# First full version of the fused involution and mixture-of-experts block, written as five hand-synchronised engine streams with software-pipelined tiles

A Trainium2 kernel in raw Bass, reviewed for correctness before it was run.

## The reference

~~~python
import numpy as np
import jax
import jax.numpy as jnp
def _softmax(x, axis=-1):
    return jax.nn.softmax(x, axis=axis)
def _gelu(x):
    return jax.nn.gelu(x, approximate=True)
def _silu(x):
    return jax.nn.silu(x)
def _sigmoid(x):
    return jax.nn.sigmoid(x)
def _layernorm(x, axis=-1, eps=1e-05):
    m = jnp.mean(x, axis=axis, keepdims=True)
    v = jnp.var(x, axis=axis, keepdims=True)
    return (x - m) / jnp.sqrt(v + eps)
def _scatter_add(tgt, idx, src, axis=0):
    return tgt.at[idx].add(src)
def _segment_sum(src, seg, n):
    return jax.ops.segment_sum(src, seg, n)
kernel_name = 'mk_metaformer_d1_conv_nchw256_r2_8085ef'
def setup_inputs(seed: int=0):
    np.random.seed(seed)
    _w = jnp.asarray
    def _rec_inputs():
        import jax
        import jax.numpy as jnp
        _gk = jax.random.key(seed)
        x = -0.0005153 + 1.001 * jax.random.normal(jax.random.fold_in(_gk, 1), (4, 128, 56, 56), jnp.float32)
        return x
    x = _rec_inputs()
    def _L0_conv_setup():
        import jax, jax.numpy as jnp
        import numpy as np
        B, C, G, K, S, P, R = (4, 128, 16, 7, 1, 3, 4)
        H = W = 56
        key = jax.random.key(seed)
        k1, k2, k3 = jax.random.split(key, 3)
        x = jax.random.normal(k1, (B, C, H, W), jnp.float32)
        reduce_w = jax.random.normal(k2, (C // R, C), jnp.float32) * 0.05
        reduce_b = jnp.zeros((C // R,), jnp.float32)
        span_w = jax.random.normal(k3, (K * K * G, C // R), jnp.float32) * 0.05
        span_b = jnp.zeros((K * K * G,), jnp.float32)
        return {'x': x, 'reduce_w': reduce_w, 'reduce_b': reduce_b, 'span_w': span_w, 'span_b': span_b}
    _L0_conv_all = _L0_conv_setup()
    _L0_conv_in = {k: v for k, v in _L0_conv_all.items() if k in ('reduce_w', 'reduce_b', 'span_w', 'span_b')}
    del _L0_conv_all
    def _L0_ffn_setup():
        import jax, jax.numpy as jnp
        import numpy as np
        N_EXPERTS = 8
        TOP_K = 2
        key = jax.random.key(seed)
        ks = jax.random.split(key, 5)
        B, T, C, E, H = (8, 1024, 128, 8, 341)
        scale = 1.0 / np.sqrt(C)
        return {'x': jax.random.normal(ks[0], (B, T, C), dtype=jnp.float32), 'router_w': jax.random.normal(ks[1], (E, C), dtype=jnp.float32) * scale, 'w1': jax.random.normal(ks[2], (E, H, C), dtype=jnp.float32) * scale, 'w2': jax.random.normal(ks[3], (E, C, H), dtype=jnp.float32) * (1.0 / np.sqrt(H)), 'w3': jax.random.normal(ks[4], (E, H, C), dtype=jnp.float32) * scale}
    _L0_ffn_all = _L0_ffn_setup()
    _L0_ffn_in = {k: v for k, v in _L0_ffn_all.items() if k in ('router_w', 'w1', 'w2', 'w3')}
    del _L0_ffn_all
    return {'x': x, 'L0_conv_reduce_w': _L0_conv_in['reduce_w'], 'L0_conv_reduce_b': _L0_conv_in['reduce_b'], 'L0_conv_span_w': _L0_conv_in['span_w'], 'L0_conv_span_b': _L0_conv_in['span_b'], 'L0_ffn_router_w': _L0_ffn_in['router_w'], 'L0_ffn_w1': _L0_ffn_in['w1'], 'L0_ffn_w2': _L0_ffn_in['w2'], 'L0_ffn_w3': _L0_ffn_in['w3']}
def reference(x, L0_conv_reduce_w, L0_conv_reduce_b, L0_conv_span_w, L0_conv_span_b, L0_ffn_router_w, L0_ffn_w1, L0_ffn_w2, L0_ffn_w3):
    import jax
    import jax.numpy as jnp
    def _L0_conv_ref(x, reduce_w, reduce_b, span_w, span_b):
        import jax, jax.numpy as jnp
        import numpy as np
        B, C, G, K, S, P, R = (4, 128, 16, 7, 1, 3, 4)
        H = W = 56
        b, c, h_in, w_in = x.shape
        Ho = (h_in + 2 * P - K) // S + 1
        Wo = (w_in + 2 * P - K) // S + 1
        patches = jax.lax.conv_general_dilated_patches(x, (K, K), (S, S), [(P, P), (P, P)])
        patches = patches.reshape(b, G, c // G, K * K, Ho, Wo)
        if S > 1:
            xk = jax.lax.reduce_window(x, 0.0, jax.lax.add, (1, 1, S, S), (1, 1, S, S), 'VALID') / (S * S)
        else:
            xk = x
        h = jnp.einsum('bchw,oc->bohw', xk, reduce_w) + reduce_b[None, :, None, None]
        kern = jnp.einsum('bchw,oc->bohw', h, span_w) + span_b[None, :, None, None]
        kern = kern.reshape(b, G, 1, K * K, Ho, Wo)
        out = (kern * patches).sum(axis=3)
        return out.reshape(b, c, Ho, Wo)
    def _L0_ffn_ref(x, router_w, w1, w2, w3):
        import jax, jax.numpy as jnp
        import numpy as np
        N_EXPERTS = 8
        TOP_K = 2
        B, T, C = x.shape
        flat = x.reshape(-1, C)
        logits = flat @ router_w.T
        probs = jax.nn.softmax(logits, axis=-1)
        topk_probs, topk_idx = jax.lax.top_k(probs, TOP_K)
        topk_probs = topk_probs / (jnp.sum(topk_probs, axis=-1, keepdims=True) + 1e-09)
        onehot = jax.nn.one_hot(topk_idx, N_EXPERTS, dtype=flat.dtype)
        gates = jnp.einsum('nk,nke->ne', topk_probs, onehot)
        h1 = jnp.einsum('nc,ehc->neh', flat, w1)
        h3 = jnp.einsum('nc,ehc->neh', flat, w3)
        h = jax.nn.silu(h1) * h3
        y = jnp.einsum('neh,ech->nec', h, w2)
        out = jnp.einsum('ne,nec->nc', gates, y)
        return out.reshape(B, T, C)
    def _gn(v, G=32, eps=1e-05):
        B_, C_, H_, W_ = v.shape
        g = v.reshape(B_, G, C_ // G, H_, W_)
        m = jnp.mean(g, axis=(2, 3, 4), keepdims=True)
        s = jnp.var(g, axis=(2, 3, 4), keepdims=True)
        return ((g - m) / jnp.sqrt(s + eps)).reshape(v.shape)
    def _ln_c(v, eps=1e-06):
        m = jnp.mean(v, axis=1, keepdims=True)
        s = jnp.var(v, axis=1, keepdims=True)
        return (v - m) / jnp.sqrt(s + eps)
    def _ln_t(v, eps=1e-05):
        m = jnp.mean(v, axis=-1, keepdims=True)
        s = jnp.var(v, axis=-1, keepdims=True)
        return (v - m) / jnp.sqrt(s + eps)
    def _to_tokens(v):
        B_, C_, H_, W_ = v.shape
        return v.reshape(B_, C_, H_ * W_).transpose(0, 2, 1)
    def _from_tokens(t, like):
        B_, C_, H_, W_ = like.shape
        return t.transpose(0, 2, 1).reshape(B_, C_, H_, W_)
    x = x + _L0_conv_ref(_ln_c(x), L0_conv_reduce_w, L0_conv_reduce_b, L0_conv_span_w, L0_conv_span_b)
    t = _to_tokens(x)
    t = t + _L0_ffn_ref(_ln_t(t), L0_ffn_router_w, L0_ffn_w1, L0_ffn_w2, L0_ffn_w3)
    x = _from_tokens(t, x)
    return x
_drawn_inputs = setup_inputs
def setup_inputs(seed=0):
    import zlib
    import numpy as np
    out = dict(_drawn_inputs(seed))
    spreads = {'L0_conv_reduce_b': (0.0, 0.1), 'L0_conv_span_b': (0.0, 0.1)}
    factors = {}
    for name, (base, spread) in spreads.items():
        noise = np.random.default_rng([zlib.crc32(name.encode()), seed]).standard_normal(out[name].shape)
        drawn = base * np.exp(spread * noise) if base else spread * noise
        out[name] = jnp.asarray(drawn.astype(out[name].dtype))
    for name, factor in factors.items():
        out[name] = (out[name] * factor).astype(out[name].dtype)
    return out
~~~

## The kernel

A first version; none has passed the check yet.

The kernel runs the whole block over 28 tiles of 8 image rows. Channel norm runs four tiles ahead, the 7x7 involution two ahead, token norm and routing one ahead, and the last expert's tail one behind. Each tile is cut into 24 steps, so that one hidden chunk of an expert and one pair of involution taps share a step on TensorE, while VectorE, ScalarE and GpSimd consume the results. The `span`, `w1`/`w3` and gate `select` products use float32r hi/lo splits for near-fp32 accuracy. All ordering comes from counting semaphores that never reset, with wait values computed from the tile number.

~~~python
from contextlib import ExitStack
import concourse.bass as bass
from concourse import mybir
F32 = mybir.dt.float32
F32R = mybir.dt.float32r
U32 = mybir.dt.uint32
ALU = mybir.AluOpType
ACT = mybir.ActivationFunctionType
AX = mybir.AxisListType.X
B, C, H, W = 4, 128, 56, 56
GROUPS, KS, PAD, RED = 16, 7, 3, 32
EXPERTS, HID = 8, 341
LN_C_EPS, LN_T_EPS, GATE_EPS = 1e-6, 1e-5, 1e-9
ROWS = 8
N = ROWS * W
SUBS, SUB = 4, N // 4
PER_IMG = H // ROWS
TILES = B * PER_IMG
PW = W + 2 * PAD
IMG = (H + 2 * PAD) * PW
CPE = 3
HC = -(-HID // CPE)
CH = EXPERTS * CPE
PAIRS = [(dy * PW + dx, 1) for dy in range(KS) for dx in (0, 2, 4)] + [(dy * PW + 6, PW) for dy in (0, 2, 4)]
SINGLE = 6 * PW + 6
TAPS = len(PAIRS) + 1
TAP_ORDER = [(dy * KS + dx + i) for dy in range(KS) for dx in (0, 2, 4) for i in (0, 1)] + [
    (dy + i) * KS + 6 for dy in (0, 2, 4) for i in (0, 1)] + [KS * KS - 1]
BY_VECTOR = (5, 10, 15, 20)
BY_POOL = [u for u in range(2, TAPS - 1) if u not in BY_VECTOR]
POOL_OPS = len(BY_POOL) + 1
PRING = 3
STEPS = CH
UNITS_AT = {s: [] for s in range(STEPS)}
_u = 0
for _s in range(1, STEPS):
    for _ in range(2 if _s in (9, 17) else 1):
        UNITS_AT[_s].append(_u)
        _u += 1
assert _u == TAPS
LAG = 2
BANK_AT = {s: [] for s in range(STEPS)}
BANK_AT[0].append(("conv", "h"))
BANK_AT[3].append(("ln2", "x1_t"))
BANK_AT[4].append(("ln1", "x_t"))
BANK_AT[10].append(("ln2", "xn2"))
BANK_AT[12].append(("ln2", "logits"))
BANK_AT[12].append(("ln1", "xn"))
for _e in range(EXPERTS):
    BANK_AT[CPE * _e + 2].append(("ffn", f"gate{_e}"))
BANK_AT[23].append(("ln2", "gates_t"))
AHEAD = {"ln1": 4, "conv": 2, "ln2": 1, "ffn": 0, "tail": -1}
def bodies():
    out = []
    for t in range(-4, TILES + 1):
        stages = tuple(s for s, a in AHEAD.items() if 0 <= t + a < TILES)
        first = t == 0 or t + AHEAD["conv"] == 0 or t + AHEAD["ln2"] == 0 or t + AHEAD["ln1"] == 0
        if out and out[-1][2] == stages and not out[-1][3] and not first:
            out[-1][1] = t + 1
        else:
            out.append([t, t + 1, stages, first])
    return [(a, b, s) for a, b, s, _ in out]
def bank_uses(stages):
    return [name for s in range(STEPS) for stage, name in BANK_AT[s] if stage in stages]
def build(nc, x, w_red, b_red, w_span, router, w1, w3, w2, ident, select, iota, out):
    with ExitStack() as ctx:
        def sb(name, shape, dt=F32):
            return ctx.enter_context(nc.sbuf_tensor(name, shape, dt))
        def psum(name, shape):
            return ctx.enter_context(nc.psum_tensor(name, shape, F32))
        def sem(name):
            return ctx.enter_context(nc.semaphore(name))
        kern_ps = psum("kern_ps", [C, 2, 2, 512])
        h1_ps = psum("h1_ps", [C, 512])
        h3_ps = psum("h3_ps", [C, 512])
        y_ps = psum("y_ps", [C, 512])
        bank = psum("bank", [C, 512])
        w1_hi, w1_lo = sb("w1_hi", [C, CH * HC], F32R), sb("w1_lo", [C, CH * HC], F32R)
        w3_hi, w3_lo = sb("w3_hi", [C, CH * HC], F32R), sb("w3_lo", [C, CH * HC], F32R)
        w2_sb = sb("w2_sb", [HC, CH, C])
        span = sb("span", [98, KS * KS * C], F32R)
        red_sb = sb("red_sb", [C, 3 * RED])
        bred_sb = sb("bred_sb", [3 * RED, 1])
        router_sb = sb("router_sb", [C, EXPERTS])
        ident_sb = sb("ident_sb", [C, C])
        select_raw = sb("select_raw", [40, EXPERTS * C])
        select_sb = sb("select_sb", [40, EXPERTS * C], F32R)
        iota_sb = sb("iota_sb", [SUB, SUBS, EXPERTS])
        minus_half = sb("minus_half", [SUB, SUBS])
        euler = sb("euler", [SUB, SUBS * EXPERTS])
        xn = sb("xn", [C, 2 * IMG])
        x_ln = sb("x_ln", [C, N])
        x_res = sb("x_res", [C, N])
        h_stack = sb("h_stack", [98, N], F32R)
        h_full = sb("h_full", [2 * RED, N])
        prod = sb("prod", [C, PRING, 2 * N])
        prod_v = sb("prod_v", [C, 2 * N])
        acc_p = sb("acc_p", [C, 2 * N])
        acc_v = sb("acc_v", [C, 2 * N])
        single = sb("single", [C, N])
        tok = {k: sb(f"tok_{k}", [SUB, SUBS, C]) for k in ("ln1", "ln2")}
        stats = {k: sb(f"stats_{k}", [SUB, SUBS, 6]) for k in ("ln1", "ln2")}
        mv = {k: sb(f"mv_{k}", [SUB, SUBS, 2]) for k in ("ln1", "ln2")}
        veps = {k: sb(f"veps_{k}", [SUB, SUBS]) for k in ("ln1", "ln2")}
        rstd = {k: sb(f"rstd_{k}", [SUB, SUBS]) for k in ("ln1", "ln2")}
        shift = {k: sb(f"shift_{k}", [SUB, SUBS]) for k in ("ln1", "ln2")}
        logits = sb("logits", [SUB, SUBS, EXPERTS])
        lmax = sb("lmax", [SUB, SUBS])
        ldiff = sb("ldiff", [SUB, SUBS, EXPERTS])
        lexp = sb("lexp", [SUB, SUBS, EXPERTS])
        lsum = sb("lsum", [SUB, SUBS])
        rsum = sb("rsum", [SUB, SUBS])
        probs = sb("probs", [SUB, SUBS, EXPERTS])
        top = sb("top", [SUB, SUBS, EXPERTS])
        top_at = sb("top_at", [SUB, SUBS, EXPERTS], U32)
        top_atf = sb("top_atf", [SUB, SUBS, 2])
        gden = sb("gden", [SUB, SUBS])
        grec = sb("grec", [SUB, SUBS])
        gtop = sb("gtop", [SUB, SUBS, 2])
        hot0 = sb("hot0", [SUB, SUBS, EXPERTS])
        hot1 = sb("hot1", [SUB, SUBS, EXPERTS])
        gates = sb("gates", [SUB, SUBS, 40])
        gate_t = sb("gate_t", [40, N], F32R)
        gate_f = sb("gate_f", [40, N])
        x1 = sb("x1", [C, N])
        x1_res = sb("x1_res", [C, N])
        xn2 = sb("xn2", [C, N])
        xf_hi, xf_lo = sb("xf_hi", [C, N], F32R), sb("xf_lo", [C, N], F32R)
        silu = sb("silu", [HC, 2, N])
        hid = sb("hid", [HC, 3, N])
        gate_b = sb("gate_b", [C, 2, N])
        gy = sb("gy", [C, 2, N])
        y_acc = sb("y_acc", [C, N])
        y_out = sb("y_out", [C, N])
        s_const = sem("s_const")
        s_stage = sem("s_stage")
        s_piece_hi = sem("s_piece_hi")
        s_piece_lo = sem("s_piece_lo")
        s_piece_b = sem("s_piece_b")
        s_set = sem("s_set")
        s_setp = sem("s_setp")
        s_sel = sem("s_sel")
        s_bank = sem("s_bank")
        s_bank_out = sem("s_bank_out")
        s_x_ln = sem("s_x_ln")
        s_x_res = sem("s_x_res")
        s_ln = {k: sem(f"s_{k}_v") for k in ("ln1", "ln2")}
        s_rstd = {k: sem(f"s_{k}_rstd") for k in ("ln1", "ln2")}
        s_tok = {k: sem(f"s_{k}_tok") for k in ("ln1", "ln2")}
        s_h_lo = sem("s_h_lo")
        s_kern = sem("s_kern")
        s_prod = sem("s_prod")
        s_accv = sem("s_accv")
        s_accp = sem("s_accp")
        s_x1 = sem("s_x1")
        s_x1_res = sem("s_x1_res")
        s_rt = sem("s_rt")
        s_exp = sem("s_exp")
        s_gate_lo = sem("s_gate_lo")
        s_xf_hi = sem("s_xf_hi")
        s_xf_lo = sem("s_xf_lo")
        s_h1 = sem("s_h1")
        s_silu = sem("s_silu")
        s_h3 = sem("s_h3")
        s_hid = sem("s_hid")
        s_w2 = sem("s_w2")
        s_gy = sem("s_gy")
        s_y = sem("s_y")
        s_out = sem("s_out")
        RT = 17
        NCONST = 8
        span_pieces = [("span", i) for i in range(KS)]
        w_pieces = [(w, i) for w in ("w1", "w3") for i in range(4)]
        PIECES = span_pieces + w_pieces
        WCOLS = CH * HC // 4
        SCOLS = KS * C
        def after(eng, s, per, tile, k):
            v = tile * per + k
            if not isinstance(v, int) or v > 0:
                eng.wait_ge(s, v)
        def run(eng, body):
            base = 0
            for first, end, stages in bodies():
                uses = len(bank_uses(stages))
                if end - first == 1:
                    body(first, stages, base)
                else:
                    with eng.Fori(first, end) as t:
                        body(t, stages, (t - first) * uses + base)
                base += uses * (end - first)
        def bank_count(stages, base, name):
            return base + bank_uses(stages).index(name) + 1
        def xn_at(tile):
            return ((tile // PER_IMG) % 2) * IMG + (tile % PER_IMG) * (ROWS * PW)
        def window(start, pair_step=None):
            pdim = list(xn[:, 0:1].ap[0])
            dims = ([[pair_step, 2]] if pair_step else []) + [[PW, ROWS], [1, W]]
            return bass.AP(tensor=xn[:, 0:1].tensor, offset=start, ap=[pdim] + dims)
        def rows(ap):
            return ap.rearrange("p (r w) -> p r w", w=W)
        def pair_rows(ap):
            return ap.rearrange("p (i r w) -> p i r w", i=2, w=W)
        block = ctx.enter_context(nc.Block())
        @block.sync
        def _(sp):
            for dst, src in ((ident_sb[:], ident), (red_sb[:], w_red), (bred_sb[:], b_red), (router_sb[:], router),
                             (select_raw[:], select), (iota_sb[:].rearrange("p a b -> p (a b)"), iota)):
                sp.dma_start(dst, src).then_inc(s_const, 16)
            for i, (kind, k) in enumerate(PIECES):
                if i >= PRING:
                    sp.wait_ge(s_piece_lo, i - PRING + 1)
                if i - PRING in range(len(span_pieces)):
                    sp.wait_ge(s_piece_b, i - PRING + 1)
                if kind == "span":
                    sp.dma_start(prod[0:98, i % PRING, 0:SCOLS], w_span[:, k * SCOLS:(k + 1) * SCOLS]).then_inc(s_stage, 16)
                else:
                    src = (w1 if kind == "w1" else w3)[:, k * WCOLS:(k + 1) * WCOLS]
                    sp.dma_start(prod[:, i % PRING, 0:WCOLS], src).then_inc(s_stage, 16)
            sp.dma_start(w2_sb[:].rearrange("p a b -> p (a b)"), w2).then_inc(s_const, 16)
            def body(t, stages, base):
                if "ln1" in stages:
                    after(sp, s_tok["ln1"], 1, t + AHEAD["ln1"], 0)
                    sp.dma_start(x_ln[:], x[:, bass.ds((t + AHEAD["ln1"]) * N, N)]).then_inc(s_x_ln, 16)
                if "conv" in stages:
                    after(sp, s_accp, POOL_OPS, t + AHEAD["conv"], 0)
                    sp.dma_start(x_res[:], x[:, bass.ds((t + AHEAD["conv"]) * N, N)]).then_inc(s_x_res, 16)
                if "tail" in stages:
                    after(sp, s_y, EXPERTS, t - 1, EXPERTS)
                    sp.dma_start(out[:, bass.ds((t - 1) * N, N)], y_out[:]).then_inc(s_out, 16)
            run(sp, body)
            sp.wait_ge(s_out, 16 * TILES)
        @block.tensor
        def _(pe):
            mm = nc.tensor.matmul
            def body(t, stages, base):
                f, c = t, t + AHEAD["conv"]
                used = [0]
                def take_bank():
                    v = base + used[0]
                    if not isinstance(v, int) or v > 0:
                        pe.wait_ge(s_bank_out, v)
                    used[0] += 1
                def bank_use(stage, name):
                    if name == "gates_t":
                        pe.wait_ge(s_set, 2)
                    take_bank()
                    if name == "h":
                        i = mm(bank[0:3 * RED, 0:N], red_sb[:], window(xn_at(c) + PAD * PW + PAD), start=True, stop=True)
                    elif name in ("x_t", "x1_t"):
                        if name == "x_t":
                            after(pe, s_x_ln, 16, t + AHEAD["ln1"], 16)
                        else:
                            after(pe, s_x1, 3, t + AHEAD["ln2"], 3)
                        src = x_ln if name == "x_t" else x1
                        for k in range(SUBS):
                            i = nc.tensor.transpose(bank[0:SUB, k * C:(k + 1) * C], src[:, k * SUB:(k + 1) * SUB], ident_sb[:])
                    elif name in ("xn", "xn2"):
                        after(pe, s_tok[stage], 1, t + AHEAD[stage], 1)
                        for k in range(SUBS):
                            i = nc.tensor.transpose(bank[:, k * SUB:(k + 1) * SUB], tok[stage][:, k, :], ident_sb[0:SUB, 0:SUB])
                    elif name == "logits":
                        for k in range(SUBS):
                            i = mm(bank[0:SUB, k * EXPERTS:(k + 1) * EXPERTS], xn2[:, k * SUB:(k + 1) * SUB], router_sb[:],
                                   start=True, stop=True)
                    elif name == "gates_t":
                        after(pe, s_rt, RT, t + AHEAD["ln2"], RT)
                        for k in range(SUBS):
                            i = nc.tensor.transpose(bank[0:40, k * SUB:(k + 1) * SUB], gates[:, k, :], ident_sb[0:SUB, 0:SUB])
                    else:
                        e = int(name[4:])
                        if e == 0:
                            after(pe, s_gate_lo, 1, f, 1)
                        i = mm(bank[:, 0:N], select_sb[:, e * C:(e + 1) * C], gate_t[:], start=True, stop=True)
                    i.then_inc(s_bank, 1)
                def unit(u):
                    if u == 0:
                        after(pe, s_h_lo, 1, c, 1)
                        after(pe, s_prod, TAPS, c, 0)
                    elif u >= 2:
                        after(pe, s_prod, TAPS, c, u - 1)
                    for i in range(2 if u < TAPS - 1 else 1):
                        k = 2 * u + i
                        last = mm(kern_ps[:, u % 2, i, 0:N], span[:, k * C:(k + 1) * C], h_stack[:], start=True, stop=True)
                    last.then_inc(s_kern, 1)
                def hidden(j, ps, hi, lo, done):
                    a, b = j * HC, (j + 1) * HC
                    mm(ps[0:HC, 0:N], hi[:, a:b], xf_hi[:], start=True, stop=False)
                    mm(ps[0:HC, 0:N], hi[:, a:b], xf_lo[:], start=False, stop=False)
                    mm(ps[0:HC, 0:N], lo[:, a:b], xf_hi[:], start=False, stop=True).then_inc(done, 1)
                def down(tile, j):
                    after(pe, s_hid, CH, tile, j + 1)
                    if j % CPE == 0:
                        after(pe, s_gy, EXPERTS, tile, j // CPE)
                    mm(y_ps[:, 0:N], w2_sb[:, j, :], hid[:, j % 3, :], start=j % CPE == 0,
                       stop=j % CPE == CPE - 1).then_inc(s_w2, 1)
                for j in range(STEPS):
                    if j < LAG:
                        if "tail" in stages:
                            down(f - 1, CH - LAG + j)
                    elif "ffn" in stages:
                        down(f, j - LAG)
                    if j == 0 and "conv" in stages:
                        bank_use("conv", "h")
                    if "ffn" in stages:
                        if j == 0:
                            after(pe, s_xf_lo, 1, f, 1)
                        after(pe, s_silu, CH, f, j)
                        hidden(j, h1_ps, w1_hi, w1_lo, s_h1)
                    if "conv" in stages:
                        for u in UNITS_AT[j]:
                            unit(u)
                    if "ffn" in stages:
                        after(pe, s_hid, CH, f, j)
                        hidden(j, h3_ps, w3_hi, w3_lo, s_h3)
                    for stage, name in BANK_AT[j]:
                        if stage in stages and name != "h":
                            bank_use(stage, name)
            pe.wait_ge(s_const, 16 * 7)
            pe.wait_ge(s_sel, 1)
            pe.wait_ge(s_set, 2)
            pe.wait_ge(s_setp, 2)
            pe.wait_ge(s_piece_lo, len(PIECES))
            pe.wait_ge(s_piece_b, len(span_pieces))
            run(pe, body)
        @block.scalar
        def _(act):
            act_f = nc.scalar.activation
            for i, (kind, k) in enumerate(PIECES):
                act.wait_ge(s_stage, 16 * (i + 1))
                if kind == "span":
                    dst = span[:, k * SCOLS:(k + 1) * SCOLS]
                    act_f(dst, prod[0:98, i % PRING, 0:SCOLS], ACT.Copy).then_inc(s_piece_hi, 1)
                    act.wait_ge(s_piece_lo, i + 1)
                    act_f(span[96:97, k * SCOLS:(k + 1) * SCOLS], prod[96:97, i % PRING, 0:SCOLS],
                          ACT.Copy).then_inc(s_piece_b, 1)
                else:
                    dst = (w1_hi if kind == "w1" else w3_hi)[:, k * WCOLS:(k + 1) * WCOLS]
                    act_f(dst, prod[:, i % PRING, 0:WCOLS], ACT.Copy).then_inc(s_piece_hi, 1)
            act.wait_ge(s_const, 16 * 7)
            act_f(select_sb[:], select_raw[:], ACT.Copy).then_inc(s_sel, 1)
            act.wait_ge(s_setp, 2)
            def body(t, stages, base):
                f, c = t, t + AHEAD["conv"]
                used = [0]
                def bank_use(stage, name):
                    used[0] += 1
                    act.wait_ge(s_bank, base + used[0])
                    if name == "h":
                        act_f(h_full[RED:2 * RED, :], bank[RED:2 * RED, 0:N], ACT.Identity, bias=bred_sb[RED:2 * RED, 0:1])
                        i = act_f(h_stack[0:3 * RED, :], bank[0:3 * RED, 0:N], ACT.Identity, bias=bred_sb[:, 0:1])
                    elif name in ("x_t", "x1_t"):
                        i = act_f(tok[stage][:], bank[0:SUB, :].rearrange("p (a b) -> p a b", a=SUBS), ACT.Copy)
                    elif name == "xn":
                        dst = window(xn_at(t + AHEAD["ln1"]) + PAD * PW + PAD)
                        i = act_f(dst, rows(bank[:, 0:N]), ACT.Copy)
                    elif name == "xn2":
                        after(act, s_xf_lo, 1, t + AHEAD["ln2"], 0)
                        i = act_f(xn2[:], bank[:, 0:N], ACT.Copy)
                    elif name == "logits":
                        i = act_f(logits[:], bank[0:SUB, 0:SUBS * EXPERTS].rearrange("p (a b) -> p a b", a=SUBS), ACT.Copy)
                    elif name == "gates_t":
                        act_f(gate_f[:], bank[0:40, 0:N], ACT.Copy)
                        i = act_f(gate_t[:], bank[0:40, 0:N], ACT.Copy)
                    else:
                        e = int(name[4:])
                        after(act, s_gy, EXPERTS, f, e - 1)
                        i = act_f(gate_b[:, e % 2, :], bank[:, 0:N], ACT.Copy)
                    i.then_inc(s_bank_out, 1)
                def normalise(stage, tile):
                    after(act, s_ln[stage], 4, tile, 4)
                    for k in range(SUBS):
                        i = act_f(tok[stage][:, k, :], tok[stage][:, k, :], ACT.Identity,
                                  bias=shift[stage][:, k:k + 1], scale=rstd[stage][:, k:k + 1])
                    i.then_inc(s_tok[stage], 1)
                for j in range(STEPS):
                    if j == 0 and "ffn" in stages:
                        after(act, s_h3, CH, f, 0)
                        act_f(xf_hi[:], xn2[:], ACT.Copy).then_inc(s_xf_hi, 1)
                    if j == 0 and "conv" in stages:
                        bank_use("conv", "h")
                    if "ffn" in stages:
                        after(act, s_h1, CH, f, j + 1)
                        after(act, s_hid, CH, f, j - 1)
                        act_f(silu[:, j % 2, :], h1_ps[0:HC, 0:N], ACT.Silu).then_inc(s_silu, 1)
                    for stage, name in BANK_AT[j]:
                        if stage in stages and name != "h":
                            bank_use(stage, name)
                    if j == 8 and "ln2" in stages:
                        normalise("ln2", t + AHEAD["ln2"])
                    if j == 9 and "ln1" in stages:
                        normalise("ln1", t + AHEAD["ln1"])
                    if j == STEPS - 1 and "ln2" in stages:
                        after(act, s_y, EXPERTS, t, 1)
                        act_f(x1_res[:], x1[:], ACT.Copy).then_inc(s_x1_res, 1)
            run(act, body)
        @block.vector
        def _(dve):
            v = nc.vector
            v.memset(h_stack[96:98, :].bitcast(F32), 1.0).then_inc(s_set, 1)
            v.memset(gates[:], 0.0).then_inc(s_set, 1)
            for i, (kind, k) in enumerate(PIECES):
                dve.wait_ge(s_stage, 16 * (i + 1))
                dve.wait_ge(s_piece_hi, i + 1)
                if kind == "span":
                    hi = span[64:98, k * SCOLS:(k + 1) * SCOLS]
                    v.tensor_tensor(hi, prod[64:98, i % PRING, 0:SCOLS], hi.bitcast(F32), ALU.subtract).then_inc(s_piece_lo, 1)
                else:
                    hi, lo = (w1_hi, w1_lo) if kind == "w1" else (w3_hi, w3_lo)
                    v.tensor_tensor(lo[:, k * WCOLS:(k + 1) * WCOLS], prod[:, i % PRING, 0:WCOLS],
                                    hi[:, k * WCOLS:(k + 1) * WCOLS].bitcast(F32), ALU.subtract).then_inc(s_piece_lo, 1)
            dve.wait_ge(s_piece_b, len(span_pieces))
            dve.wait_ge(s_const, 16 * 7)
            dve.wait_ge(s_set, 2)
            dve.wait_ge(s_setp, 2)
            def body(t, stages, base):
                f, c, l = t, t + AHEAD["conv"], t + AHEAD["ln2"]
                def ln(stage, k, name, eps):
                    tile = t + AHEAD[stage]
                    if k == 0:
                        dve.wait_ge(s_bank_out, bank_count(stages, base, name))
                        for q in range(SUBS):
                            i = v.bn_stats(stats[stage][:, q, :], tok[stage][:, q, :])
                    elif k == 1:
                        dve.wait_ge(s_set, 2)
                        after(dve, s_ln[stage], 4, tile, 1)
                        for q in range(SUBS):
                            i = v.bn_aggr(mv[stage][:, q, :], stats[stage][:, q, :])
                    elif k == 2:
                        after(dve, s_ln[stage], 4, tile, 2)
                        i = v.tensor_scalar(veps[stage][:], mv[stage][:, :, 1], eps, None, ALU.add)
                    else:
                        after(dve, s_rstd[stage], 1, tile, 1)
                        i = v.scalar_tensor_tensor(out=shift[stage][:], in0=mv[stage][:, :, 0], scalar=-1.0,
                                                   in1=rstd[stage][:], op0=ALU.mult, op1=ALU.mult)
                    i.then_inc(s_ln[stage], 1)
                def router_step(k):
                    if k == 0:
                        dve.wait_ge(s_bank_out, bank_count(stages, base, "logits"))
                        i = v.tensor_reduce(lmax[:], logits[:], AX, ALU.max)
                    elif k == 2:
                        after(dve, s_exp, 1, l, 1)
                        i = v.tensor_reduce(lsum[:], lexp[:], AX, ALU.add)
                    else:
                        if k in (5, 6):
                            dve.wait_ge(s_set, 2)
                        after(dve, s_rt, RT, l, k)
                    if k == 1:
                        i = v.tensor_tensor(ldiff[:], logits[:], lmax[:].unsqueeze(2).broadcast_to([SUB, SUBS, EXPERTS]), ALU.subtract)
                    elif k == 3:
                        i = v.reciprocal(rsum[:], lsum[:])
                    elif k == 4:
                        i = v.tensor_tensor(probs[:], lexp[:], rsum[:].unsqueeze(2).broadcast_to([SUB, SUBS, EXPERTS]), ALU.mult)
                    elif k == 5:
                        for q in range(SUBS):
                            i = v.max(top[:, q, :], probs[:, q, :])
                    elif k == 6:
                        for q in range(SUBS):
                            i = v.max_index(top_at[:, q, :], top[:, q, :], probs[:, q, :])
                    elif k == 7:
                        i = v.tensor_copy(top_atf[:], top_at[:, :, 0:2])
                    elif k == 8:
                        i = v.tensor_tensor(gden[:], top[:, :, 0], top[:, :, 1], ALU.add)
                    elif k == 9:
                        i = v.tensor_scalar(gden[:], gden[:], GATE_EPS, None, ALU.add)
                    elif k == 10:
                        i = v.reciprocal(grec[:], gden[:])
                    elif k == 11:
                        i = v.tensor_tensor(gtop[:], top[:, :, 0:2], grec[:].unsqueeze(2).broadcast_to([SUB, SUBS, 2]), ALU.mult)
                    elif k in (12, 13):
                        i = v.tensor_tensor((hot0, hot1)[k - 12][:], iota_sb[:],
                                            top_atf[:, :, k - 12:k - 11].broadcast_to([SUB, SUBS, EXPERTS]), ALU.is_equal)
                    elif k in (14, 15):
                        hot = (hot0, hot1)[k - 14]
                        i = v.tensor_tensor(hot[:], hot[:], gtop[:, :, k - 14:k - 13].broadcast_to([SUB, SUBS, EXPERTS]), ALU.mult)
                    elif k == 16:
                        v.tensor_tensor(gates[:, :, 0:EXPERTS], hot0[:], hot1[:], ALU.add)
                        i = v.tensor_tensor(gates[:, :, 32:32 + EXPERTS], hot0[:], hot1[:], ALU.add)
                    i.then_inc(s_rt, 1)
                def unit(u):
                    after(dve, s_kern, TAPS, c, u + 1)
                    start = xn_at(c)
                    if u == TAPS - 1:
                        g = POOL_OPS - 1
                        after(dve, s_accp, POOL_OPS, c, g - PRING + 1)
                        v.tensor_tensor(rows(prod[:, g % PRING, 0:N]), rows(kern_ps[:, u % 2, 0, 0:N]),
                                        window(start + SINGLE), ALU.mult).then_inc(s_prod, 1)
                        return
                    if u == 0:
                        dst = acc_p[:]
                    elif u == 1:
                        dst = acc_v[:]
                    elif u in BY_VECTOR:
                        dst = prod_v[:]
                        after(dve, s_accv, len(BY_VECTOR), c, BY_VECTOR.index(u))
                    else:
                        g = BY_POOL.index(u)
                        after(dve, s_accp, POOL_OPS, c, max(g - PRING + 1, 0))
                        dst = prod[:, g % PRING, :]
                    if u == 0:
                        after(dve, s_x1, 3, c, 0)
                    v.tensor_tensor(pair_rows(dst), kern_ps[:, u % 2, :, 0:N].rearrange("p i (r w) -> p i r w", w=W),
                                    window(start + PAIRS[u][0], PAIRS[u][1]), ALU.mult).then_inc(s_prod, 1)
                def own_sum(u):
                    after(dve, s_prod, TAPS, c, u + 1)
                    after(dve, s_accv, len(BY_VECTOR), c, BY_VECTOR.index(u))
                    v.tensor_tensor(acc_v[:], acc_v[:], prod_v[:], ALU.add).then_inc(s_accv, 1)
                def sum_x1(k):
                    if k == 0:
                        after(dve, s_accp, POOL_OPS, l, POOL_OPS)
                        after(dve, s_accv, len(BY_VECTOR), l, len(BY_VECTOR))
                        i = v.tensor_tensor(acc_v[:], acc_v[:], acc_p[:], ALU.add)
                    elif k == 1:
                        after(dve, s_x1, 3, l, 1)
                        after(dve, s_x1_res, 1, l, 0)
                        i = v.tensor_tensor(x1[:], acc_v[:, 0:N], acc_v[:, N:2 * N], ALU.add)
                    else:
                        after(dve, s_x1, 3, l, 2)
                        i = v.tensor_tensor(x1[:], x1[:], single[:], ALU.add)
                    i.then_inc(s_x1, 1)
                def gated(tile, e, stages, base):
                    after(dve, s_w2, CH, tile, CPE * (e + 1))
                    after(dve, s_y, EXPERTS, tile, e - 1)
                    v.tensor_tensor(gy[:, e % 2, :], y_ps[:, 0:N], gate_b[:, e % 2, :], ALU.mult).then_inc(s_gy, 1)
                for j in range(STEPS):
                    if j == 0 and "ffn" in stages:
                        after(dve, s_xf_hi, 1, f, 1)
                        v.tensor_tensor(xf_lo[:], xn2[:], xf_hi[:].bitcast(F32), ALU.subtract).then_inc(s_xf_lo, 1)
                    if j == 0 and "conv" in stages:
                        dve.wait_ge(s_bank_out, bank_count(stages, base, "h"))
                        v.tensor_tensor(h_stack[RED:2 * RED, :], h_full[RED:2 * RED, :],
                                        h_stack[RED:2 * RED, :].bitcast(F32), ALU.subtract).then_inc(s_h_lo, 1)
                    if j == 1 and "ln2" in stages:
                        sum_x1(0)
                        sum_x1(1)
                        sum_x1(2)
                    if "conv" in stages:
                        for u in UNITS_AT[j]:
                            unit(u)
                    if j == 2 and "tail" in stages:
                        gated(f - 1, EXPERTS - 1, stages, base)
                    if j >= 5 and (j - 5) % CPE == 0 and "ffn" in stages:
                        e = (j - 5) // CPE
                        dve.wait_ge(s_bank_out, bank_count(stages, base, f"gate{e}"))
                        gated(f, e, stages, base)
                    if "ln2" in stages:
                        if j in (4, 5):
                            ln("ln2", j - 4, "x1_t", LN_T_EPS)
                        if j == 6:
                            ln("ln2", 2, "x1_t", LN_T_EPS)
                        if j == 8:
                            ln("ln2", 3, "x1_t", LN_T_EPS)
                        if j == 13:
                            router_step(0)
                        if j == 14:
                            router_step(1)
                    if "ffn" in stages:
                        after(dve, s_silu, CH, f, j + 1)
                        after(dve, s_h3, CH, f, j + 1)
                        if j >= 3:
                            after(dve, s_w2, CH, f, j - 2)
                        else:
                            after(dve, s_w2, CH, f, j - 2)
                        v.tensor_tensor(hid[:, j % 3, :], silu[:, j % 2, :], h3_ps[0:HC, 0:N], ALU.mult).then_inc(s_hid, 1)
                    if "conv" in stages:
                        for u in UNITS_AT[j]:
                            if u in BY_VECTOR:
                                own_sum(u)
                    if "ln1" in stages:
                        if j in (5, 6, 7):
                            ln("ln1", j - 5, "x_t", LN_C_EPS)
                        if j == 9:
                            ln("ln1", 3, "x_t", LN_C_EPS)
                    if "ln2" in stages and j >= 18:
                        for k in range(2 + 3 * (j - 18), min(2 + 3 * (j - 17), RT)):
                            router_step(k)
                    if j == STEPS - 1 and "ln2" in stages:
                        dve.wait_ge(s_bank_out, bank_count(stages, base, "gates_t"))
                        v.tensor_tensor(gate_t[32:40, :], gate_f[32:40, :], gate_t[32:40, :].bitcast(F32),
                                        ALU.subtract).then_inc(s_gate_lo, 1)
            run(dve, body)
        @block.gpsimd
        def _(pool):
            g = nc.gpsimd
            g.memset(xn[:], 0.0).then_inc(s_setp, 1)
            g.memset(minus_half[:], -0.5)
            g.memset(euler[:], 2.718281828459045).then_inc(s_setp, 1)
            pool.wait_ge(s_setp, 2)
            pool.wait_ge(s_piece_lo, len(PIECES))
            def body(t, stages, base):
                f, c, l = t, t + AHEAD["conv"], t + AHEAD["ln2"]
                def rsqrt(stage):
                    after(pool, s_ln[stage], 4, t + AHEAD[stage], 3)
                    after(pool, s_tok[stage], 1, t + AHEAD[stage], 0)
                    g.tensor_tensor(rstd[stage][:], veps[stage][:], minus_half[:], ALU.pow).then_inc(s_rstd[stage], 1)
                def unit(u):
                    if u in BY_POOL:
                        after(pool, s_prod, TAPS, c, u + 1)
                        k = BY_POOL.index(u)
                        after(pool, s_accp, POOL_OPS, c, k)
                        g.tensor_tensor(acc_p[:], acc_p[:], prod[:, k % PRING, :], ALU.add).then_inc(s_accp, 1)
                    elif u == TAPS - 1:
                        after(pool, s_prod, TAPS, c, TAPS)
                        after(pool, s_x_res, 16, c, 16)
                        after(pool, s_x1, 3, c, 0)
                        g.tensor_tensor(single[:], x_res[:], prod[:, (POOL_OPS - 1) % PRING, 0:N], ALU.add).then_inc(s_accp, 1)
                def add_expert(tile, e):
                    after(pool, s_gy, EXPERTS, tile, e + 1)
                    after(pool, s_y, EXPERTS, tile, e)
                    if e == 0:
                        after(pool, s_x1_res, 1, tile, 1)
                        i = g.tensor_tensor(y_acc[:], x1_res[:], gy[:, 0, :], ALU.add)
                    elif e < EXPERTS - 1:
                        i = g.tensor_tensor(y_acc[:], y_acc[:], gy[:, e % 2, :], ALU.add)
                    else:
                        after(pool, s_out, 16, tile, 0)
                        i = g.tensor_tensor(y_out[:], y_acc[:], gy[:, e % 2, :], ALU.add)
                    i.then_inc(s_y, 1)
                for j in range(STEPS):
                    if j == 2 and "tail" in stages:
                        add_expert(f - 1, EXPERTS - 1)
                    if j >= 5 and (j - 5) % CPE == 0 and "ffn" in stages:
                        add_expert(f, (j - 5) // CPE)
                    if j == 7 and "ln2" in stages:
                        rsqrt("ln2")
                    if j == 8 and "ln1" in stages:
                        rsqrt("ln1")
                    if "conv" in stages:
                        for u in UNITS_AT[j]:
                            unit(u)
                    if j == 15 and "ln2" in stages:
                        after(pool, s_rt, RT, l, 2)
                        g.tensor_tensor(lexp[:].rearrange("p a b -> p (a b)"), euler[:],
                                        ldiff[:].rearrange("p a b -> p (a b)"), ALU.pow).then_inc(s_exp, 1)
            run(pool, body)
def kernel(x, L0_conv_reduce_w, L0_conv_reduce_b, L0_conv_span_w, L0_conv_span_b, L0_ffn_router_w,
           L0_ffn_w1, L0_ffn_w2, L0_ffn_w3):
    import numpy as np
    import concourse.bacc as bacc
    from concourse.bass_utils import run_bass_kernel_spmd
    f = np.float32
    x = np.asarray(x)
    xt = np.ascontiguousarray(x.reshape(B, C, H * W).transpose(1, 0, 2).reshape(C, B * H * W))
    w_red = np.ascontiguousarray(np.tile(np.asarray(L0_conv_reduce_w).T, (1, 3)))
    b_red = np.ascontiguousarray(np.tile(np.asarray(L0_conv_reduce_b), 3).reshape(3 * RED, 1))
    sw = np.asarray(L0_conv_span_w).reshape(GROUPS, KS * KS, RED)[:, TAP_ORDER, :]
    sw = np.repeat(sw.transpose(2, 1, 0), C // GROUPS, axis=2).reshape(RED, KS * KS * C)
    sbias = np.asarray(L0_conv_span_b).reshape(GROUPS, KS * KS)[:, TAP_ORDER]
    sbias = np.repeat(sbias.T, C // GROUPS, axis=1).reshape(1, KS * KS * C)
    w_span = np.ascontiguousarray(np.concatenate([sw, sw, sw, sbias, sbias], axis=0))
    def chunks(w):
        p = np.zeros((EXPERTS, CPE * HC, C), f)
        p[:, :HID] = w
        return p.reshape(CH, HC, C)
    w1 = np.ascontiguousarray(chunks(np.asarray(L0_ffn_w1)).reshape(CH * HC, C).T)
    w3 = np.ascontiguousarray(chunks(np.asarray(L0_ffn_w3)).reshape(CH * HC, C).T)
    w2 = np.ascontiguousarray(chunks(np.asarray(L0_ffn_w2).transpose(0, 2, 1)).transpose(1, 0, 2).reshape(HC, CH * C))
    select = np.zeros((40, EXPERTS, C), f)
    for e in range(EXPERTS):
        select[e, e] = 1.0
        select[32 + e, e] = 1.0
    arrays = {
        "x": xt, "w_red": w_red, "b_red": b_red, "w_span": w_span,
        "router": np.ascontiguousarray(np.asarray(L0_ffn_router_w).T), "w1": w1, "w3": w3, "w2": w2,
        "ident": np.eye(C, dtype=f), "select": select.reshape(40, EXPERTS * C),
        "iota": np.ascontiguousarray(np.broadcast_to(np.tile(np.arange(EXPERTS, dtype=f), SUBS), (SUB, SUBS * EXPERTS))),
    }
    nc = bacc.Bacc("TRN2", target_bir_lowering=False, num_devices=1)
    args = [nc.dram_tensor(f"in_{n}", a.shape, mybir.dt.from_np(a.dtype), kind="ExternalInput").ap() for n, a in arrays.items()]
    out = nc.dram_tensor("out", (C, B * H * W), F32, kind="ExternalOutput").ap()
    build(nc, *args, out)
    r = run_bass_kernel_spmd(nc, [{f"in_{n}": a for n, a in arrays.items()}], core_ids=[0])
    got = r.results[0]["out"]
    return np.ascontiguousarray(got.reshape(C, B, H * W).transpose(1, 0, 2).reshape(B, C, H, W))
~~~

## The check

The check is the build for the chip, then a run in the instruction-level simulator with its race detector on. The run must end, and the outputs must be finite and agree with the reference within bounds. The ways it can end:

A. it passes
B. a data race: two accesses to the same memory (SBUF, PSUM or DRAM) that nothing orders, a PSUM bank conflict among them
C. a semaphore race: a wait that different increments can meet, or an increment or clear that is not ordered with a wait and can change what the wait sees
D. deadlock or hang: instructions wait on each other for ever, whether the build finds the cycle, the simulator stops, or the run times out
E. NaN or inf turns up in an output or on the way
F. wrong values: finite, but they differ from the reference by more than the check allows
G. a read of memory that was never written or still holds another tile's data, or an access out of bounds
H. the build refuses the kernel: no space, an operand or instruction that the hardware rules do not allow, or a check of the builder such as low-precision accumulation
I. the chip stops the program with an error

## The review, before the run

**Space.** PSUM is full: `kern_ps` takes 4 banks, and `h1_ps`, `h3_ps`, `y_ps` and `bank` take one each. SBUF comes to roughly 191 KB per partition, under the usable 208 KiB.

**Indices and layout, safe.**
- `TAP_ORDER` has 49 entries for 24 pairs plus one single.
- The window's last row is 6*8+13 = 61, inside the 62-row padded image.
- Conv of tile c needs `xn` of tile c+1, which was written one trip earlier. VectorE's wait on the `h` bank count covers it.

**Counts, safe.**
- Prod ring: `g - PRING + 1` frees exactly the slot's previous user, and the single tap's g=18 waits for 16 pool sums.
- `hid` ring: `j - 2` means down(j-3) is done.
- `silu`, `gate_b`, `tok`, `x1`, `x1_res`, `xf_hi` and `xf_lo` each have a wait, direct or transitive, before reuse.
- `bank` alternates strictly between `s_bank` and `s_bank_out`.

**Numerics, safe.** The `span` rows are hi, hi, lo, bias hi, bias lo against h hi, h lo, h hi, 1, 1. Routing stays in fp32.

**Program order against waits: the least trusted place.** Take trip t=0 (f=0, c=2), the first with both `ffn` and `conv`, at step j=5.

TensorE starts the step with `down(f, j - LAG)`, which is down(0, 3). Since 3 % CPE == 0, it executes `after(pe, s_gy, EXPERTS, tile, j // CPE)`, a wait for `s_gy >= 1`. Only `gated(0, 0)` on VectorE gives that increment. TensorE's `unit(u)` for this step comes later in its stream.

VectorE at j=5 runs `for u in UNITS_AT[j]: unit(u)` before the `gated` branch. `UNITS_AT[5]` is [4], so it first executes `after(dve, s_kern, TAPS, c, u + 1)`, a wait for `s_kern >= 55`. TensorE has issued units 0 to 3 of tile 2, so the count is 54. The 55th increment is unit 4, behind the blocked `down(0, 3)`.

TensorE waits for `gated(0, 0)`, VectorE waits for unit 4, and each is behind the other's wait. Both streams are in order and no other engine increments `s_gy` or `s_kern`. The same cycle exists at every step 3e+5 with e from 0 to 6, while conv is active. It also exists at step 2 with a tail: down(f, 0) needs `s_gy >= 8f`, while `gated(f-1, 7)` sits behind unit 1. Issuing `gated` before the units on VectorE, or `down` after the units on TensorE, would break it.

Trips -4 to -1 have no `ffn`, so they never reach `down`. Tracing their norm, conv and router steps finds no cycle. TensorE's other waits are met earlier: `hidden` waits on `s_silu` and `s_hid` from step j-1. Pool's `add_expert` precedes its units, but VectorE's ring waits look back to earlier steps.

**A second fault, later.** At t=28, `gated(f - 1, EXPERTS - 1, ...)` reads `gate_b[:, 1]`. Trip 27 has no `ln2`, so nothing makes VectorE wait for ScalarE's gate7 eviction. `s_w2` and `s_y` do not imply it. That is an unordered access, but the run must first get past t=0.

**Startup doubts.** Three piece DMAs can be in flight on `s_stage`, with waits at 16, 32 and 48. The Trainium skill's page "DMA: Bandwidth & Descriptors" says a later DMA's partial increments can fill an earlier count. A strict detector could report this before the hang. `s_const` is safe, because every wait is for all seven DMAs.

**Build doubts.** `h_stack[96:98]` is written through a float32 view and then feeds a float32r matmul. `window` builds an access pattern with a runtime offset. The `h` matmul pairs a 2-D output with a 3-D moving operand. No line here shows any of these being refused.

Chances: A 1%, B 5%, C 10%, D 70%, E 1%, F 2%, G 2%, H 8%, I 1%.

Forecast: D

## The result

The version failed with a semaphore race.

~~~text
SemaphoreRace: Activation (I-2468) waits for semaphore $101 s_stage >= 16, which can be met by SP (I-58) (incremented it to 16) and also by SP (I-60) (incremented it to 48): on hardware the wait may pass after either.
~~~

## The repair

A later version passed the same check. Against the failing version:

~~~diff
--- before.py
+++ after.py
@@ -30,6 +30,7 @@
 BY_POOL = [u for u in range(2, TAPS - 1) if u not in BY_VECTOR]
 POOL_OPS = len(BY_POOL) + 1
 PRING = 3
+GW = 72
 STEPS = CH
 UNITS_AT = {s: [] for s in range(STEPS)}
 _u = 0
@@ -119,9 +120,10 @@
         gtop = sb("gtop", [SUB, SUBS, 2])
         hot0 = sb("hot0", [SUB, SUBS, EXPERTS])
         hot1 = sb("hot1", [SUB, SUBS, EXPERTS])
-        gates = sb("gates", [SUB, SUBS, 40])
+        gates = sb("gates", [SUB, SUBS, GW])
         gate_t = sb("gate_t", [40, N], F32R)
         gate_f = sb("gate_f", [40, N])
+        nothing = sb("nothing", [1, 1])
         x1 = sb("x1", [C, N])
         x1_res = sb("x1_res", [C, N])
         xn2 = sb("xn2", [C, N])
@@ -133,7 +135,7 @@
         y_acc = sb("y_acc", [C, N])
         y_out = sb("y_out", [C, N])
         s_const = sem("s_const")
-        s_stage = sem("s_stage")
+        s_stage = [sem(f"s_stage{i}") for i in range(PRING)]
         s_piece_hi = sem("s_piece_hi")
         s_piece_lo = sem("s_piece_lo")
         s_piece_b = sem("s_piece_b")
@@ -178,6 +180,9 @@
             v = tile * per + k
             if not isinstance(v, int) or v > 0:
                 eng.wait_ge(s, v)
+        def after_apart(s, per, tile, k):
+            after(nc.vector, s, per, tile, k)
+            nc.vector.memset(nothing[:], 0.0)
         def run(eng, body):
             base = 0
             for first, end, stages in bodies():
@@ -212,10 +217,10 @@
                 if i - PRING in range(len(span_pieces)):
                     sp.wait_ge(s_piece_b, i - PRING + 1)
                 if kind == "span":
-                    sp.dma_start(prod[0:98, i % PRING, 0:SCOLS], w_span[:, k * SCOLS:(k + 1) * SCOLS]).then_inc(s_stage, 16)
+                    sp.dma_start(prod[0:98, i % PRING, 0:SCOLS], w_span[:, k * SCOLS:(k + 1) * SCOLS]).then_inc(s_stage[i % PRING], 16)
                 else:
                     src = (w1 if kind == "w1" else w3)[:, k * WCOLS:(k + 1) * WCOLS]
-                    sp.dma_start(prod[:, i % PRING, 0:WCOLS], src).then_inc(s_stage, 16)
+                    sp.dma_start(prod[:, i % PRING, 0:WCOLS], src).then_inc(s_stage[i % PRING], 16)
             sp.dma_start(w2_sb[:].rearrange("p a b -> p (a b)"), w2).then_inc(s_const, 16)
             def body(t, stages, base):
                 if "ln1" in stages:
@@ -241,8 +246,6 @@
                         pe.wait_ge(s_bank_out, v)
                     used[0] += 1
                 def bank_use(stage, name):
-                    if name == "gates_t":
-                        pe.wait_ge(s_set, 2)
                     take_bank()
                     if name == "h":
                         i = mm(bank[0:3 * RED, 0:N], red_sb[:], window(xn_at(c) + PAD * PW + PAD), start=True, stop=True)
@@ -265,7 +268,7 @@
                     elif name == "gates_t":
                         after(pe, s_rt, RT, t + AHEAD["ln2"], RT)
                         for k in range(SUBS):
-                            i = nc.tensor.transpose(bank[0:40, k * SUB:(k + 1) * SUB], gates[:, k, :], ident_sb[0:SUB, 0:SUB])
+                            i = nc.tensor.transpose(bank[0:GW, k * SUB:(k + 1) * SUB], gates[:, k, :], ident_sb[0:SUB, 0:SUB])
                     else:
                         e = int(name[4:])
                         if e == 0:
@@ -326,7 +329,7 @@
         def _(act):
             act_f = nc.scalar.activation
             for i, (kind, k) in enumerate(PIECES):
-                act.wait_ge(s_stage, 16 * (i + 1))
+                act.wait_ge(s_stage[i % PRING], 16 * (i // PRING + 1))
                 if kind == "span":
                     dst = span[:, k * SCOLS:(k + 1) * SCOLS]
                     act_f(dst, prod[0:98, i % PRING, 0:SCOLS], ACT.Copy).then_inc(s_piece_hi, 1)
@@ -399,7 +402,7 @@
             v.memset(h_stack[96:98, :].bitcast(F32), 1.0).then_inc(s_set, 1)
             v.memset(gates[:], 0.0).then_inc(s_set, 1)
             for i, (kind, k) in enumerate(PIECES):
-                dve.wait_ge(s_stage, 16 * (i + 1))
+                dve.wait_ge(s_stage[i % PRING], 16 * (i // PRING + 1))
                 dve.wait_ge(s_piece_hi, i + 1)
                 if kind == "span":
                     hi = span[64:98, k * SCOLS:(k + 1) * SCOLS]
@@ -421,8 +424,7 @@
                         for q in range(SUBS):
                             i = v.bn_stats(stats[stage][:, q, :], tok[stage][:, q, :])
                     elif k == 1:
-                        dve.wait_ge(s_set, 2)
-                        after(dve, s_ln[stage], 4, tile, 1)
+                        after_apart(s_ln[stage], 4, tile, 1)
                         for q in range(SUBS):
                             i = v.bn_aggr(mv[stage][:, q, :], stats[stage][:, q, :])
                     elif k == 2:
@@ -442,8 +444,9 @@
                         i = v.tensor_reduce(lsum[:], lexp[:], AX, ALU.add)
                     else:
                         if k in (5, 6):
-                            dve.wait_ge(s_set, 2)
-                        after(dve, s_rt, RT, l, k)
+                            after_apart(s_rt, RT, l, k)
+                        else:
+                            after(dve, s_rt, RT, l, k)
                     if k == 1:
                         i = v.tensor_tensor(ldiff[:], logits[:], lmax[:].unsqueeze(2).broadcast_to([SUB, SUBS, EXPERTS]), ALU.subtract)
                     elif k == 3:
@@ -517,7 +520,7 @@
                         after(dve, s_x1, 3, l, 2)
                         i = v.tensor_tensor(x1[:], x1[:], single[:], ALU.add)
                     i.then_inc(s_x1, 1)
-                def gated(tile, e, stages, base):
+                def gated(tile, e):
                     after(dve, s_w2, CH, tile, CPE * (e + 1))
                     after(dve, s_y, EXPERTS, tile, e - 1)
                     v.tensor_tensor(gy[:, e % 2, :], y_ps[:, 0:N], gate_b[:, e % 2, :], ALU.mult).then_inc(s_gy, 1)
@@ -529,6 +532,13 @@
                         dve.wait_ge(s_bank_out, bank_count(stages, base, "h"))
                         v.tensor_tensor(h_stack[RED:2 * RED, :], h_full[RED:2 * RED, :],
                                         h_stack[RED:2 * RED, :].bitcast(F32), ALU.subtract).then_inc(s_h_lo, 1)
+                    if j == 1 and "tail" in stages:
+                        dve.wait_ge(s_bank_out, base)
+                        gated(f - 1, EXPERTS - 1)
+                    if j >= 4 and (j - 4) % CPE == 0 and "ffn" in stages:
+                        e = (j - 4) // CPE
+                        dve.wait_ge(s_bank_out, bank_count(stages, base, f"gate{e}"))
+                        gated(f, e)
                     if j == 1 and "ln2" in stages:
                         sum_x1(0)
                         sum_x1(1)
@@ -536,12 +546,6 @@
                     if "conv" in stages:
                         for u in UNITS_AT[j]:
                             unit(u)
-                    if j == 2 and "tail" in stages:
-                        gated(f - 1, EXPERTS - 1, stages, base)
-                    if j >= 5 and (j - 5) % CPE == 0 and "ffn" in stages:
-                        e = (j - 5) // CPE
-                        dve.wait_ge(s_bank_out, bank_count(stages, base, f"gate{e}"))
-                        gated(f, e, stages, base)
                     if "ln2" in stages:
                         if j in (4, 5):
                             ln("ln2", j - 4, "x1_t", LN_T_EPS)
@@ -556,10 +560,7 @@
                     if "ffn" in stages:
                         after(dve, s_silu, CH, f, j + 1)
                         after(dve, s_h3, CH, f, j + 1)
-                        if j >= 3:
-                            after(dve, s_w2, CH, f, j - 2)
-                        else:
-                            after(dve, s_w2, CH, f, j - 2)
+                        after(dve, s_w2, CH, f, j - 2)
                         v.tensor_tensor(hid[:, j % 3, :], silu[:, j % 2, :], h3_ps[0:HC, 0:N], ALU.mult).then_inc(s_hid, 1)
                     if "conv" in stages:
                         for u in UNITS_AT[j]:
@@ -616,10 +617,10 @@
                         i = g.tensor_tensor(y_out[:], y_acc[:], gy[:, e % 2, :], ALU.add)
                     i.then_inc(s_y, 1)
                 for j in range(STEPS):
-                    if j == 2 and "tail" in stages:
+                    if j == 1 and "tail" in stages:
                         add_expert(f - 1, EXPERTS - 1)
-                    if j >= 5 and (j - 5) % CPE == 0 and "ffn" in stages:
-                        add_expert(f, (j - 5) // CPE)
+                    if j >= 4 and (j - 4) % CPE == 0 and "ffn" in stages:
+                        add_expert(f, (j - 4) // CPE)
                     if j == 7 and "ln2" in stages:
                         rsqrt("ln2")
                     if j == 8 and "ln1" in stages:
~~~

## Which parts matter

Each of these was run through the same check:

- only the part of the repair at lines 33 to 125 (from `STEPS = CH`) of the failing version: was refused by the build ("AssertionError: matmul output partition dimension mismatch: expected 72 (lhsT free dimension), but got 40 /   line 326, in _: run(pe, body) /   line 188, in run: body(first, stages, base)")
- only the part of the repair at lines 539 to 622 (from `if j == 2 and "tail" in stages:`) of the failing version: failed with a semaphore race, as before
- the repair without its part at lines 244 to 329 (from `if name == "gates_t":`) of the failing version: was refused by the build ("AssertionError: matmul output partition dimension mismatch: expected 72 (lhsT free dimension), but got 40 /   line 329, in _: run(pe, body) /   line 191, in run: body(first, stages, base)")
- the repair without its part at lines 445 to 532 (from `dve.wait_ge(s_set, 2)`) of the failing version: deadlocked ("DeadlockException: Deadlock detected! / simulate(): machine quiescent with 40 timeline(s) still parked — deadlock: /   core 0 I-2590: parked on SemWait { wait: SyncWait { sync_type: semaphore, id: 132, ant_name: Some("s_h1"), wait_mode: sem_ge_imm, wait_value: Some(6), wait_reg: None }, receive_overhead_ns: 4 }")

## Why

**The fault.** All fifteen staging DMAs raise one semaphore. SP issues each piece with `.then_inc(s_stage, 16)`. Its waits, on `s_piece_lo` under `if i >= PRING:` and on `s_piece_b` below that, both begin at i = `PRING`, so with `PRING = 3` pieces 0, 1 and 2 start with nothing between them. Piece 3 needs `s_piece_lo >= 1` and `s_piece_b >= 1`, which come only after VectorE and ScalarE have handled piece 0.

ScalarE's first act is `act.wait_ge(s_stage, 16 * (i + 1))` with i = 0, a wait for 16. Up to three DMAs can raise the count before it passes, to 16, 32 and 48. Nothing orders their completions. The message names exactly this: the wait for `s_stage >= 16` can be met by the increment to 16 and also by the one to 48. A count of 16 therefore does not say that piece 0 is in `prod[0:98, 0, ...]`. VectorE's `dve.wait_ge(s_stage, 16 * (i + 1))` has the same form, though the message names only Activation.

**What removes it.** The repair makes `s_stage` a list of `PRING` semaphores. Piece i raises `s_stage[i % PRING]`, and both readers wait for `16 * (i // PRING + 1)`. The DMA for piece i is issued only after `s_piece_lo >= i - PRING + 1`. VectorE gives that increment after its own wait on the previous piece of the slot, and after `s_piece_hi`, which ScalarE gives after its wait. So each semaphore has one DMA in flight, and a full count can only mean that piece. This is a cure and does not merely silence the report.

The per-slot semaphores alone were not run. The part at lines 539 to 622 alone gave the race as before. The repair without its part at lines 445 to 532 no longer reported the race and ran on into a deadlock. The `s_stage` lines are the only ones in the repair that touch that semaphore.

**A second fault behind it.** In the failing version TensorE begins step 5 with `down(f, j - LAG)` and issues `unit(u)` later in the step. VectorE at step 5 runs `unit(u)` first and `gated` after it. At t = 0, `down(0, 3)` waits for `s_gy >= 1` from `gated(0, 0)`. That call sits behind VectorE's wait for `s_kern >= 55`, which is TensorE's unit 4, behind `down(0, 3)`. The repair moves `gated` one step earlier and ahead of the units. By the code this cycle is real, but it was not run on its own.

The deadlock run does not prove that old order. It lacks the new `gated` calls (inserted at line 532), while the old ones are still deleted, so `gated` is never called. ScalarE's `s_h1 >= 6` is t = 0, j = 5. The sixth `s_h1` comes from TensorE's `hidden` in step 5, after `down(0, 3)`, whose `s_gy` never rises.

**A third change.** `dve.wait_ge(s_bank_out, base)` orders the last expert's `gate_b` eviction before the tail's `gated`. Whether its absence fails the check was not run.

**No part in the race.** `GW`, the wider `gates` and its transpose, `after_apart` with `nothing`, and the merged `if j >= 3` branches leave `s_stage` alone. The two build refusals show only that `gates` and the output slice `bank[0:GW, ...]` must change together. Nothing shown settles why 72 columns or the memset in `after_apart` were wanted, or whether the check needs them.

## On a chip

Yes. The Trainium skill's page "DMA: Bandwidth & Descriptors" says that two DMAs in flight on one semaphore let the later one's early engine completions fill the earlier one's count, and reports stale reads seen on trn2. By its rule for a DMA issued from SP, a 98-partition piece uses 14 engines and 2 counts are written at once, so three pieces give 6 counts before any data lands; ScalarE could then copy a partly landed `prod` slot into `span` and leave wrong weights. The arithmetic is computed from that rule and was not measured on this kernel.

## The review in hindsight

The review named the cause and chose another letter. Under "Startup doubts" it wrote "Three piece DMAs can be in flight on `s_stage`, with waits at 16, 32 and 48", cited the partial increments, and added "A strict detector could report this before the hang". It then gave C 10% and D 70%.

The step that went wrong was treating this as a doubt about a strict detector. The page it cited states the hazard outright and gives the rule of one semaphore per in-flight slot. The code meets every condition: `if i >= PRING:` leaves pieces 0 to 2 unthrottled, and one `s_stage` serves them all.

Order of events should then have decided. The `for i, (kind, k) in enumerate(PIECES):` loop stands before `run(act, body)` in ScalarE's stream, so its first wait comes ahead of anything in trip 0. The check runs with the race detector on. A fault in the prologue is met before a deadlock at t = 0, step 5.

The deadlock trace itself holds by the code: 50 + 4 = 54 increments of `s_kern` against a wait for 55. The repair reorders those same lines. Its tail observation about `gate_b` also matches a wait that the repair adds. Its `s_const` line is right: every wait there is for all seven DMAs.

## What to carry to other kernels

For every semaphore that DMAs raise, count how many can be in flight at once and compare that with the values waited for. A wait meant for only some of those in flight can be met with the help of the others' counts; the Trainium skill's page "DMA: Bandwidth & Descriptors" asks for one semaphore per in-flight slot. A ring of N staging slots wants N semaphores, with waits counted per slot and a slot's next DMA issued only after its readers have passed their waits and finished reading the slot, as in the version that passed. When several faults are found, place each in its engine's instruction stream, because within one stream one in the prologue is met before one in the loop.
